# A change to a kernel

A Trainium2 kernel in raw Bass. Each change is traced through the code before it is run; then its result is given, and at the end why.

## The inputs

From the reference program:

~~~python
kernel_name = 'mk_flamingo_gated_d1_seqx_r8_9eaa69'
~~~

The reference program's inputs, by name, type and shape:

~~~text
x: float32 [64, 64, 256]
ctx_2048: float32 [64, 64, 256]
g_xattn: float32 [1]
g_ffn: float32 [1]
L0_ffn_gate_w: float32 [32, 256]
L0_ffn_bias_corr: float32 [32]
L0_ffn_up_w: float32 [32, 128, 256]
L0_ffn_down_w: float32 [32, 256, 128]
L0_ffn_shared_up_w: float32 [512, 256]
L0_ffn_shared_down_w: float32 [256, 512]
~~~

## The kernel

This version passes the check below. Parts that the changes do not touch are left out, as marked.

~~~python
import numpy as np
import concourse.bass as bass
from concourse import mybir
from contextlib import ExitStack
def gated_xattn_moe_block(nc, x, ctx_rows, ctx_cols, gates, gate_w, bias, shared_up, shared_down, expert_w, out):
    fp32, bf16, u32, i32 = mybir.dt.float32, mybir.dt.bfloat16, mybir.dt.uint32, mybir.dt.int32
    ALU, ACT, AX = mybir.AluOpType, mybir.ActivationFunctionType, mybir.AxisListType
    P = 128
    D = 256
    S = 64
    E, G, K = 32, 8, 4
    EG = E // G
    TOKENS = x.shape[0] * P * x.shape[2] // D
    TILES = TOKENS // P
    J = 4
    GROUPS = TILES // J
    TG = J * P
    HS = 512
    HC = HS // P
    DC = D // P
    ROW = D + E
    EPS = 1e-5
    ROUTED_SCALE = 2.5
    BIG, LOW = 3.0e38, -3.0e38
    RING = 4
    BEFORE_EXPERTS = 3
    EARLY = 2
    FILL = 1, 4, 2, 2, 2
    tok_rows = nc.dram_tensor("tok_rows", (TOKENS + P, ROW), fp32, kind="Internal").ap()
    ctx = ExitStack()
    with ctx:
        def sb(name, shape, dt=fp32):
            return ctx.enter_context(nc.sbuf_tensor(name, shape, dt))
        def sem(name):
            return ctx.enter_context(nc.semaphore(name))
        def wait(eng, semaphore, value):
            if not isinstance(value, int) or value > 0:
                eng.wait_ge(semaphore, value)
        def wait_apart(eng, semaphore, value):
            eng.wait_ge(semaphore, value)
            eng.sem_inc(waits_carried, 1)
        def span(first, end, step):
            return first, end - step + 1, step
        ident = sb("ident", [P, P])
        tri = sb("tri", [P, P], bf16)
        ones = sb("ones", [P, P], bf16)
        slot_col = sb("slot_col", [P, 1])
        spare_col = sb("spare_col", [P, 1])
        slot_row = sb("slot_row", [P, P])
        restart = sb("restart", [P, E, TILES])
        plus_minus = sb("plus_minus", [1, 2])
        minus_half = sb("minus_half", [P, J])
        zeros = sb("zeros", [P, ROW])
        biasb = sb("biasb", [P, E])
        gin = sb("gin", [P, 2])
        tg = sb("tg", [P, 2])
        wscale = sb("wscale", [P, 1])
        gwT = sb("gwT", [P, DC, E])
        suT = sb("suT", [P, DC, HS])
        sdT = sb("sdT", [P, HC, D])
        rows_all = sb("rows_all", [P, TILES, D])
        c4 = [sb(f"c4_{i}", [P, J, D]) for i in range(2)]
        ct4 = [sb(f"ct4_{i}", [P, J, DC, P]) for i in range(2)]
# ... lines 64 to 90 left out
        group_sel = sb("group_sel", [P, J * G])
        masked = sb("masked", [P, J * G, EG])
        exp_in = sb("exp_in", [P, J, E + K])
        exp_top = sb("exp_top", [P, J, 8])
        exp_rep = sb("exp_rep", [P, J, 8])
        exp_out = sb("exp_out", [P, J, E + K])
        picked = sb("picked", [P, J, E])
        pick_sum = sb("pick_sum", [P, J])
        pick_inv = sb("pick_inv", [P, J])
        sel_all = sb("sel_all", [P, TILES, E], bf16)
        relu_h = [sb(f"relu_h_{i}", [P, TG]) for i in range(2)]
        hT = sb("hT", [P, HC, TG])
        upto = sb("upto", [P, E, TILES])
        picks = sb("picks", [P, E, TILES])
        marks = sb("marks", [P, 8, 4], bf16)
        slot_marks = sb("slot_marks", [P, E, 4])
        rank_half = sb("rank_half", [P, E])
        in_sign = sb("in_sign", [P, E])
        rank = sb("rank", [P, E])
        bounds = sb("bounds", [P, 2, 8])
        from_lo = q4[0][:, 0, :, :].rearrange("p j (k q) -> p (j k) q", q=P)
        onehot = sb("onehot", [P, 8, P], bf16)
        prefix = sb("prefix", [P, 8, P], bf16)
        compared = sig_all[:, :, :, :, :].rearrange("p i b c d -> p (i b c d)").bitcast(bf16).rearrange("p (e t) -> p e t", t=P)
        in_tile = sb("in_tile", [P, E])
        tok_a = sb("tok_a", [P, E])
# ... lines 117 to 126 left out
        psum = ctx.enter_context(nc.psum_tensor("psum", [P, 8 * 512], fp32))
        bank = [psum[:, 512 * i:512 * i + 512] for i in range(8)]
        logits = [psum[:, 1024 * i:1024 * i + 1024] for i in range(2)]
        waits_carried = sem("waits_carried")
        params_loaded = sem("params_loaded")
# ... lines 132 to 137 left out
        q_zeroed = sem("q_zeroed")
        consts_ready = sem("consts_ready")
        zeros_ready = sem("zeros_ready")
        marks_ready = sem("marks_ready")
# ... lines 142 to 148 left out
        sig_ready = sem("sig_ready")
        pv_ready = sem("pv_ready")
        x1_ready = sem("x1_ready")
        stats2_ready = sem("stats2_ready")
        rstd2_ready = sem("rstd2_ready")
        xn_ready = sem("xn_ready")
        xt_in_psum = sem("xt_in_psum")
        xt_ready = sem("xt_ready")
        gate_ready = sem("gate_ready")
        scores_ready = sem("scores_ready")
        routed = sem("routed")
        x1_stored = [sem(f"x1_stored_{i}") for i in range(2)]
        rows_stored = [sem(f"rows_stored_{i}") for i in range(2)]
        dve_self = sem("dve_self")
        totals_ready = sem("totals_ready")
        prefix_ready = sem("prefix_ready")
        scan_ready = sem("scan_ready")
        bounds_in_psum = sem("bounds_in_psum")
        onehot_ready = sem("onehot_ready")
        prefix_copied = sem("prefix_copied")
        counts_ready = sem("counts_ready")
        tables_set = sem("tables_set")
        totals_copied = sem("totals_copied")
        bounds_copied = sem("bounds_copied")
        slot_bases_ready = sem("slot_bases_ready")
        slot_marks_in_psum = sem("slot_marks_in_psum")
        slot_marks_read = sem("slot_marks_read")
        ranks_ready = sem("ranks_ready")
        counted_dve = sem("counted_dve")
        counted_act = sem("counted_act")
        table_ready = sem("table_ready")
        up_ready = sem("up_ready")
        relu_done = sem("relu_done")
        h_ready = sem("h_ready")
        y_ready = sem("y_ready")
# ... lines 184 to 198 left out
        def nth(b, par):
            return b - par
        @block.sync
        def _(sp):
            def tiles(b):
                return rows_all[:, bass.ds(b * J, J), :]
            def load_x(b, par):
                sp.dma_start(tiles(b).rearrange("p j d -> p (j d)"), x[bass.ds(b, 1)].rearrange("g p f -> p (g f)")).then_inc(x_loaded[par], 16)
            def load_ctx_rows(b, par):
                sp.dma_start(c4[par][:, :, :].rearrange("p j d -> p (j d)"), ctx_rows[bass.ds(b, 1)].rearrange("g p f -> p (g f)")).then_inc(ctx_loaded[par], 16)
            def load_ctx_cols(b, par):
                sp.dma_start(ct4[par][:, :, :, :].rearrange("p j c d -> p (j c d)"), ctx_cols[bass.ds(b, 1)].rearrange("g p f -> p (g f)")).then_inc(ctx_loaded[par], 16)
            load_x(0, 0)
            sp.dma_start(gin[:, :], gates).then_inc(params_loaded, 16)
            load_ctx_rows(0, 0)
            load_ctx_cols(0, 0)
            sp.dma_start(biasb[:, :], bias).then_inc(params_loaded, 16)
            sp.dma_start(gwT[:, :, :].rearrange("p c e -> p (c e)"), gate_w).then_inc(params_loaded, 16)
            load_x(1, 1)
            load_ctx_rows(1, 1)
            load_ctx_cols(1, 1)
            sp.wait_ge(zeros_ready, 1)
            sp.dma_start(tok_rows[TOKENS:TOKENS + P], zeros[:, :]).then_inc(dump_rows_zeroed, 16)
            sp.dma_start(out[TOKENS:TOKENS + P], zeros[:, 0:D]).then_inc(dump_rows_zeroed, 16)
            sp.dma_start(suT[:, :, :].rearrange("p c e -> p (c e)"), shared_up).then_inc(shared_loaded, 16)
            sp.dma_start(sdT[:, :, :].rearrange("p c e -> p (c e)"), shared_down).then_inc(shared_loaded, 16)
            def store_x1(b, par):
                sp.wait_ge(x1_ready, J * b + J)
                sp.dma_start(out_groups[bass.ds(b, 1)].rearrange("g p j d -> p (g j) d"), tiles(b)).then_inc(x1_stored[par], 16)
            def store_rows(b, par):
                sp.wait_ge(routed, b + 1)
                sp.dma_start(tok_groups[bass.ds(b, 1)].rearrange("g p j d -> p (g j) d"), rows[par][:, :, :]).then_inc(rows_stored[par], 16)
            def step(s, h, live):
                now, prev, prev2 = live
                if now and (not isinstance(s, int) or s + 2 < GROUPS):
                    sp.wait_ge(stats1_ready, s + 1)
                    load_x(s + 2, h)
                if prev:
                    if not isinstance(s, int) or s + 1 < GROUPS:
                        sp.wait_ge(logits_ready, J * s)
                        load_ctx_rows(s + 1, 1 - h)
                        sp.wait_ge(pv_ready, J * s)
                        load_ctx_cols(s + 1, 1 - h)
                    store_x1(s - 1, 1 - h)
                if prev2:
                    store_rows(s - 2, h)
            step(0, 0, (True, False, False))
            step(1, 1, (True, True, False))
            with sp.Fori(*span(2, GROUPS - 2, 2)) as s:
                for h in range(2):
                    step(s + h, h, (True, True, True))
            step(GROUPS - 2, 0, (True, True, True))
            step(GROUPS - 1, 1, (True, True, True))
            step(GROUPS, 0, (False, True, True))
            step(GROUPS + 1, 1, (False, False, True))
            def load_weights(e, r):
                sp.dma_start(wring[r][:, :], expert_w[bass.ds(e, 1)].rearrange("e p f -> p (e f)")).then_inc(weights_loaded[r], 16)
            for r in range(RING):
                load_weights(r, r)
            with sp.Fori(*span(0, E - RING, RING)) as e0:
                for r in range(RING):
                    sp.wait_ge(ye_in_psum, e0 + r + 1)
                    load_weights(e0 + r + RING, r)
        @block.gpsimd
        def _(pool):
            pool.memset(zeros[:, :], 0.0).then_inc(zeros_ready, 1)
            pool.memset(ident[:, :], 0.0).then_inc(pool_self, 1)
            pool.memset(minus_half[:, :], -0.5).then_inc(pool_self, 1)
            pool.wait_ge(pool_self, 2)
            pool.affine_select(out=ident[:, :], in_=ident[:, :], compare_op=ALU.not_equal, fill=1.0, base=0,
                               pattern=[[-1, P]], channel_multiplier=1).then_inc(consts_ready, 1)
            pool.memset(ones[:, :], 1.0).then_inc(consts_ready, 1)
            pool.memset(plus_minus[:, 0:1], 1.0).then_inc(consts_ready, 1)
            pool.wait_ge(consts_ready, 2)
            pool.affine_select(out=tri[:, :], in_=ones[:, :], compare_op=ALU.is_ge, fill=0.0, base=0,
                               pattern=[[1, P]], channel_multiplier=-1).then_inc(consts_ready, 1)
            pool.iota(slot_col[:, :], pattern=[[0, 1]], base=0, channel_multiplier=1,
                      allow_small_or_imprecise_dtypes=True).then_inc(consts_ready, 1)
            pool.iota(slot_row[:, :], pattern=[[1, P]], base=0, channel_multiplier=0,
                      allow_small_or_imprecise_dtypes=True).then_inc(consts_ready, 1)
            def norm1(b, par):
                wait_apart(pool, stats1_ready, b + 1)
                pool.tensor_scalar(ve1[:, :], mv1[par][:, :, 1], EPS, None, op0=ALU.add).then_inc(norm1_self, 1)
                pool.tensor_scalar(neg1[:, :], mv1[par][:, :, 0], -1.0, None, op0=ALU.mult).then_inc(norm1_self, 1)
                pool.wait_ge(norm1_self, 3 * b + 2)
                pool.tensor_tensor(rstd1[par][:, :], ve1[:, :], minus_half[:, :], ALU.pow).then_inc(norm1_self, 1)
                pool.wait_ge(norm1_self, 3 * b + 3)
                pool.tensor_tensor(shift1[par][:, :], neg1[:, :], rstd1[par][:, :], ALU.mult).then_inc(rstd1_ready, 1)
            def norm2(b, par):
                wait_apart(pool, stats2_ready, b + 1)
                pool.tensor_scalar(ve2[:, :], mv2[par][:, :, 1], EPS, None, op0=ALU.add).then_inc(norm2_self, 1)
                pool.wait_ge(norm2_self, b + 1)
                pool.tensor_tensor(rstd2[par][:, :], ve2[:, :], minus_half[:, :], ALU.pow).then_inc(rstd2_ready, 1)
            norm1(0, 0)
            pool.memset(plus_minus[:, 1:2], -1.0).then_inc(tables_set, 1)
            pool.iota(spare_col[:, :], pattern=[[0, 1]], base=TOKENS, channel_multiplier=1,
                      allow_small_or_imprecise_dtypes=True).then_inc(tables_set, 1)
            pool.memset(restart[:, :, :], 1.0).then_inc(tables_set, 1)
            pool.memset(marks[:, :, :], 1.0).then_inc(tables_set, 1)
            pool.wait_ge(tables_set, 4)
            pool.memset(restart[:, :, 0:1], 0.0).then_inc(tables_set, 1)
            for q in range(4):
                pool.wait_ge(tables_set, 5 + q)
                pool.iota(marks[32 * q:32 * q + 32, :, 1], pattern=[[0, 8]], base=0, channel_multiplier=1,
                          allow_small_or_imprecise_dtypes=True).then_inc(tables_set, 1)
            pool.wait_ge(tables_set, 9)
            with pool.Fori(*span(0, GROUPS - 2, 2)) as b:
                for h in range(2):
                    norm1(b + h + 1, 1 - h)
                    norm2(b + h, h)
            norm1(GROUPS - 1, 1)
            norm2(GROUPS - 2, 0)
            norm2(GROUPS - 1, 1)
            def gather(e, r):
                pool.tensor_copy(slot_tok[:, r % 8:r % 8 + 1], tok_id[:, bass.ds(e, 1)]).then_inc(index_copied, 1)
                wait_apart(pool, index_copied, e + 1)
                pool.indirect_dma_start(xe[r % RING][:, :], None, tok_rows,
                                        bass.IndirectOffsetOnAxis(ap=slot_tok[:, r % 8:r % 8 + 1], axis=0)).then_inc(gathered[r % RING], 16)
            def scatter(e, r):
                wait_apart(pool, ye_ready, e + 1)
                pool.indirect_dma_start(out, bass.IndirectOffsetOnAxis(ap=slot_tok[:, r % 8:r % 8 + 1], axis=0),
                                        y_e[r % 2][:, :], None, compute_op=ALU.add).then_inc(scattered, 16)
            pool.wait_ge(table_ready, 1)
            pool.wait_ge(dump_rows_zeroed, 32)
# ... lines 323 to 327 left out
            def add_shared(n):
                wait(pool, y_kept, J * n + J)
                pool.dma_start(out_groups[n], rows_all[:, n * J:n * J + J, :], accum_op=ALU.add).then_inc(shared_added, 16)
            for n in range(EARLY):
                add_shared(n)
            pool.wait_ge(shared_added, 16 * EARLY)
            def slots(e0, last_):
                for r in range(8):
                    scatter(e0 + r, r)
                    if not (last_ and r >= 8 - RING):
                        gather(e0 + r + RING, r + RING)
                    wait_apart(pool, scattered, 16 * e0 + 16 * (r + 1))
# ... lines 340 to 346 left out
        def _(act):
            act.wait_ge(params_loaded, 48)
            nc.scalar.activation(tg[:, :], gin[:, :], ACT.Tanh).then_inc(tanh_ready, 1)
            def normed_queries(b, par, j):
                if j == 0:
                    act.wait_ge(rstd1_ready, b + 1)
                for k in range(2):
                    own_rows = slice(S * k, S * k + S)
                    last = nc.scalar.activation(q4[par][own_rows, k, j, :], rows_all[own_rows, bass.ds(b * J + j, 1), :].rearrange("p t d -> p (t d)"),
                                                ACT.Identity, bias=shift1[par][own_rows, j:j + 1], scale=rstd1[par][own_rows, j:j + 1])
                last.then_inc(q_ready, 1)
            def sigmoid(s, j):
                t = s * J + j
                act.wait_ge(logits_ready, t + 1)
                wait(act, pv_ready, t - 1)
                nc.scalar.activation(sig[j % 2][:, :, :, :].rearrange("p b c m -> p (b c m)"), logits[j % 2], ACT.Sigmoid,
                                     scale=float(S) ** -0.5).then_inc(sig_ready, 1)
            def copy_xt(b, par, dc):
                act.wait_ge(xt_in_psum, 2 * b + dc + 1)
                nc.scalar.copy(xt4[par][:, dc, :], bank[6][:, :])
                nc.scalar.copy(xt_all[:, dc, bass.ds(b * TG, TG)], bank[6][:, :]).then_inc(xt_ready, 1)
            def score(b, par):
                act.wait_ge(gate_ready, b + 1)
                nc.scalar.activation(scores[par][:, :, :].rearrange("p j e -> p (j e)"), bank[7][:, 0:J * E],
                                     ACT.Sigmoid).then_inc(scores_ready, 1)
# ... lines 372 to 394 left out
            def relu(n, c):
                u = HC * n + c
                act.wait_ge(up_ready, u + 1)
                wait(act, h_ready, u - 1)
                nc.scalar.activation(relu_h[c % 2][:, :], bank[c % 2][:, :], ACT.Relu).then_inc(relu_done, 1)
            def square(n, c):
                act.wait_ge(relu_done, HC * n + c + 1)
                nc.scalar.activation(hT[:, c, :], relu_h[c % 2][:, :], ACT.Square).then_inc(h_ready, 1)
            def down_tile(n, j):
                t = J * n + j
                act.wait_ge(y_ready, t + 1)
                nc.scalar.activation(rows_all[:, bass.ds(t, 1), :].rearrange("p t d -> p (t d)"), bank[2 + j % 2][:, 0:D],
                                     ACT.Copy, scale=tg[:, 1:2]).then_inc(y_kept, 1)
            def piece(n, k):
                if k < HC - 2:
                    relu(n, k + 2)
                    square(n, k + 2)
                elif k < HC:
                    if n + 1 < GROUPS if isinstance(n, int) else True:
                        relu(n + 1, k - (HC - 2))
                else:
                    down_tile(n, k - HC)
                    if k == 2 * HC - 1 and (n + 1 < GROUPS if isinstance(n, int) else True):
                        square(n + 1, 0)
                        square(n + 1, 1)
            for j in range(J):
                normed_queries(0, 0, j)
            step(0, 0, (True, False, False))
            step(1, 1, (True, True, False))
            with act.Fori(*span(2, GROUPS - 2, 2)) as s:
                for h in range(2):
                    step(s + h, h, (True, True, True))
# ... lines 427 to 429 left out
            def follow(count):
                for _ in range(count):
                    n, k = pieces.pop(0)
                    if (n, k) == (0, HC):
                        for par in range(2):
                            act.wait_ge(x1_stored[par], 16 * GROUPS // 2)
                    piece(n, k)
            score(GROUPS - 2, 0)
            for c in range(2):
                relu(0, c)
                square(0, c)
            copy_xt(GROUPS - 1, 1, 0)
            copy_xt(GROUPS - 1, 1, 1)
            follow(FILL[0])
            score(GROUPS - 1, 1)
            follow(FILL[1])
            act.wait_ge(totals_ready, 1)
            nc.scalar.copy(picks[:, :, TILES // 2:TILES], bank[5][:, :].rearrange("p (i e) -> p e i", e=E)).then_inc(totals_copied, 1)
            act.wait_ge(prefix_ready, 1)
            for half in range(2):
                last = nc.scalar.copy(prefix[:, 4 * half:4 * half + 4, :].rearrange("p k q -> p (k q)"), bank[6 + half][:, :])
            last.then_inc(prefix_copied, 1)
            follow(FILL[2] + FILL[3])
            for r in range(2):
                if r == 0:
                    act.wait_ge(ranks_ready, 1)
                for i, q in ((1, 2), (3, 3)):
                    act.wait_ge(counts_ready, 4 * r + i + 1)
                    for k in range(4):
                        e = 16 * r + 4 * k + q
                        last = nc.scalar.activation(compared[:, e, :], bank[4 + q][:, k * P:k * P + P], ACT.Sign,
                                                    scale=-1.0, bias=rank_half[:, e:e + 1], accum_out=in_sign[:, e:e + 1])
                    last.then_inc(counted_act, 1)
                follow(FILL[4] if r == 0 else len(pieces))
            with act.Fori(BEFORE_EXPERTS, GROUPS - 1) as n:
                for k in range(8):
                    piece(n, k)
            for k in range(8):
                piece(GROUPS - 1, k)
        @block.tensor
        def _(pe):
            pe.wait_ge(consts_ready, 6)
            def qk(s, h, j):
                t = s * J + j
                if j == 0:
                    pe.wait_ge(ctx_loaded[h], 16 * nth(s, h) + 32)
                pe.wait_ge(q_ready, t + 1)
                wait(pe, sig_ready, t - 1)
                for half in range(DC):
                    for b in range(2):
                        last = nc.tensor.matmul(bank[2 * (j % 2) + b][:, half * D:half * D + D],
                                                q4[h][:, b, j, half * P:half * P + P], c4[h][:, j, :],
                                                start=True, stop=True)
                last.then_inc(logits_ready, 1)
            def pv(s, h, j):
                t = s * J + j
                pe.wait_ge(sig_ready, t + 1)
                wait(pe, x1_ready, t - 1)
                for half in range(DC):
                    for b in range(2):
                        last = nc.tensor.matmul(bank[4 + j % 2][S * b:S * b + S, 0:D],
                                                ct4[h][:, j, half, S * b:S * b + S], sig[j % 2][:, b, half, :],
                                                start=(half == 0), stop=(half == DC - 1))
                last.then_inc(pv_ready, 1)
            def transpose_rows(b, par, dc):
                pe.wait_ge(xn_ready, b + 1)
                wait(pe, xt_ready, 2 * b + dc)
                for j in range(J):
                    last = nc.tensor.transpose(bank[6][:, j * P:j * P + P], rows[par][:, j, dc * P:dc * P + P], ident[:, :])
                last.then_inc(xt_in_psum, 1)
            def gate(b, par):
                pe.wait_ge(xt_ready, 2 * b + 2)
                for j in range(J):
                    for dc in range(DC):
                        last = nc.tensor.matmul(bank[7][:, j * E:j * E + E], xt4[par][:, dc, j * P:j * P + P],
                                                gwT[:, dc, :], start=(dc == 0), stop=(dc == DC - 1))
                last.then_inc(gate_ready, 1)
# ... lines 507 to 514 left out
                if now:
                    qk(s, h, 1)
                    pv(s, h, 0)
                    qk(s, h, 2)
                    pv(s, h, 1)
                if prev:
                    transpose_rows(s - 1, 1 - h, 0)
                if now:
                    qk(s, h, 3)
                    pv(s, h, 2)
                if prev:
                    transpose_rows(s - 1, 1 - h, 1)
            def totals():
                pe.wait_ge(routed, GROUPS)
                pe.wait_ge(pv_ready, TILES)
                for half in range(2):
                    lo = half * (TILES // 2)
                    last = nc.tensor.matmul(bank[4 + half][:, :], ones[:, :],
                                            sel_all[:, lo:lo + TILES // 2, :].rearrange("p i e -> p (i e)"), start=True, stop=True)
                last.then_inc(totals_ready, 1)
                pe.wait_ge(xt_ready, 2 * GROUPS)
                for k in range(8):
                    for q in range(4):
                        last = nc.tensor.matmul(bank[6 + k // 4][32 * q:32 * q + 32, (k % 4) * P:(k % 4) * P + P],
                                                sel_all[:, :, 4 * k + q], tri[:, :], start=True, stop=True,
                                                tile_position=(0, 32 * q))
                last.then_inc(prefix_ready, 1)
            def bounds_up():
                pe.wait_ge(scan_ready, 1)
                for k in range(8):
                    row = upto[0:1, 4 * k:4 * k + 4, :].rearrange("p e i -> p (e i)")
                    own_row = picks[0:1, 4 * k:4 * k + 4, :].rearrange("p e i -> p (e i)")
                    nc.tensor.matmul(bank[4][:, k:k + 1], row, plus_minus[0:1, 0:1], start=True, stop=False)
                    nc.tensor.matmul(bank[4][:, k:k + 1], own_row, plus_minus[0:1, 1:2], start=False, stop=True)
                    last = nc.tensor.matmul(bank[4][:, 8 + k:9 + k], row, plus_minus[0:1, 0:1], start=True, stop=True)
                last.then_inc(bounds_in_psum, 1)
            def slot_tiles():
                pe.wait_ge(onehot_ready, 1)
                pe.wait_ge(slot_bases_ready, 1)
                pe.wait_ge(prefix_copied, 1)
                for e in range(E):
                    q, k = e % 4, e // 4
                    last = nc.tensor.matmul(bank[4 + q][:, 4 * k:4 * k + 4], onehot[32 * q:32 * q + 32, k, :],
                                            marks[32 * q:32 * q + 32, k, :], start=True, stop=True, tile_position=(32 * q, 0))
                last.then_inc(slot_marks_in_psum, 1)
            def counts(r):
                if r == 0:
                    pe.wait_ge(slot_marks_read, 1)
                for i, q in enumerate((0, 2, 1, 3)):
                    if r == 1:
                        pe.wait_ge(counted_act if q >= 2 else counted_dve, 1 + q % 2)
                    for k in range(4):
                        kk = 4 * r + k
                        last = nc.tensor.matmul(bank[4 + q][:, k * P:k * P + P], onehot[32 * q:32 * q + 32, kk, :],
                                                prefix[32 * q:32 * q + 32, kk, :], start=True, stop=True,
                                                tile_position=(32 * q, 0))
                    last.then_inc(counts_ready, 1)
            def up_chunk(n, c):
                u = HC * n + c
                wait(pe, relu_done, u - 1)
                for dc in range(DC):
                    last = nc.tensor.matmul(bank[c % 2][:, :], suT[:, dc, c * P:c * P + P],
                                            xt_all[:, dc, bass.ds(n * TG, TG)], start=(dc == 0), stop=(dc == DC - 1))
                last.then_inc(up_ready, 1)
            def down_tile(n, j):
                t = J * n + j
                pe.wait_ge(h_ready, HC * n + HC)
                wait(pe, y_kept, t - 1)
                for c in range(HC):
                    last = nc.tensor.matmul(bank[2 + j % 2][:, 0:D], hT[:, c, j * P:j * P + P], sdT[:, c, :],
                                            start=(c == 0), stop=(c == HC - 1))
                last.then_inc(y_ready, 1)
            def shared_piece(n, k):
                if k < HC - 2:
                    up_chunk(n, k + 2)
                elif k < HC:
                    if n + 1 < GROUPS if isinstance(n, int) else True:
                        up_chunk(n + 1, k - (HC - 2))
                else:
                    down_tile(n, k - HC)
            def rows_T(e, r):
                pe.wait_ge(gathered[r % RING], 16 * ((e - r % RING) // RING) + 16 if isinstance(e, int) else 4 * (e - r % RING) + 16)
                wait(pe, xeT_ready, e)
                for dc in range(DC):
                    last = nc.tensor.transpose(bank[4][:, dc * P:dc * P + P], xe[r % RING][:, dc * P:dc * P + P], ident[:, :])
                last.then_inc(xe_in_psum, 1)
            def expert_up(e, r):
                pe.wait_ge(weights_loaded[r % RING], 16 * ((e - r % RING) // RING) + 16 if isinstance(e, int) else 4 * (e - r % RING) + 16)
                pe.wait_ge(xeT_ready, e + 1)
                wait(pe, he_ready, e)
                for dc in range(DC):
                    last = nc.tensor.matmul(bank[5][:, 0:P], wring[r % RING][:, dc * P:dc * P + P], xeT[r % 2][:, dc, :],
                                            start=(dc == 0), stop=(dc == DC - 1))
                last.then_inc(he_in_psum, 1)
            def expert_down(e, r):
                pe.wait_ge(he_ready, e + 1)
                wait(pe, ye_ready, e)
                nc.tensor.matmul(bank[6][:, 0:D], h_e[r % 2][:, :], wring[r % RING][:, D:2 * D],
                                 start=True, stop=True).then_inc(ye_in_psum, 1)
            pe.wait_ge(params_loaded, 48)
            pe.wait_ge(q_zeroed, 4)
            step(0, 0, (True, False, False))
            step(1, 1, (True, True, False))
            with pe.Fori(*span(2, GROUPS, 2)) as s:
                for h in range(2):
                    step(s + h, h, (True, True, True))
            pieces = [(n, k) for n in range(BEFORE_EXPERTS) for k in range(8)]
            def fill(count):
                for _ in range(count):
                    shared_piece(*pieces.pop(0))
            pe.wait_ge(shared_loaded, 32)
            pv(GROUPS - 1, 1, J - 1)
            gate(GROUPS - 2, 0)
            pe.wait_ge(sig_ready, TILES)
            up_chunk(0, 0)
            up_chunk(0, 1)
            transpose_rows(GROUPS - 1, 1, 0)
            transpose_rows(GROUPS - 1, 1, 1)
            fill(FILL[0])
            gate(GROUPS - 1, 1)
            fill(FILL[1])
            pe.wait_ge(tables_set, 9)
            totals()
            fill(FILL[2])
            bounds_up()
            fill(FILL[3])
            slot_tiles()
            counts(0)
            fill(FILL[4])
            counts(1)
            fill(len(pieces))
            rows_T(0, 0)
            def slots(n, e0, first, last_):
                for k in range(8):
                    e = e0 + k
                    expert_up(e, k)
                    if not (last_ and k == 7):
                        rows_T(e + 1, k + 1)
                    if not (first and k == 0):
                        expert_down(e - 1, k + 7)
                    shared_piece(n, k)
            slots(BEFORE_EXPERTS, 0, True, False)
            with pe.Fori(BEFORE_EXPERTS + 1, BEFORE_EXPERTS + 3) as n:
                slots(n, n * 8 - BEFORE_EXPERTS * 8, False, False)
            slots(BEFORE_EXPERTS + 3, E - 8, False, True)
            expert_down(E - 1, 7)
            for n in range(BEFORE_EXPERTS + 4, GROUPS):
# ... lines 662 to 664 left out
        def _(dve):
            V = nc.vector
            class Own:
                def __init__(self):
                    self.base, self.n = 0, 0
                def mark(self, instruction):
                    instruction.then_inc(dve_self, 1)
                    self.n += 1
                def wait(self):
                    dve.wait_ge(dve_self, self.base + self.n)
                def wait_apart(self):
                    wait_apart(dve, dve_self, self.base + self.n)
            own = Own()
            for par in range(2):
# ... lines 679 to 685 left out
            def tile(t, part=slice(0, P)):
                return rows_all[part, bass.ds(t, 1), :].rearrange("p t d -> p (t d)")
            def norm1_stats(b, par):
                wait_apart(dve, x_loaded[par], 8 * nth(b, par) + 16)
                for j in range(J):
                    own.mark(V.bn_stats(stats1[par][:, j, :], tile(b * J + j)))
                own.wait_apart()
                for j in range(J):
                    last = V.bn_aggr(mv1[par][:, j, :], stats1[par][:, j, :])
                last.then_inc(stats1_ready, 1)
            def residual(s, h, j):
                t = s * J + j
                dve.wait_ge(pv_ready, t + 1)
                V.scalar_tensor_tensor(tile(t), bank[4 + j % 2][:, 0:D], tg[:, 0:1], tile(t),
                                       op0=ALU.mult, op1=ALU.add).then_inc(x1_ready, 1)
                wait_apart(dve, x1_ready, t + 1)
                own.mark(V.bn_stats(stats2[:, j, :], tile(t)))
                if j == J - 1:
                    own.wait_apart()
                    for k in range(J):
                        last = V.bn_aggr(mv2[h][:, k, :], stats2[:, k, :])
                    last.then_inc(stats2_ready, 1)
            def norm2_apply(b, par):
                dve.wait_ge(rstd2_ready, b + 1)
                if not isinstance(b, int) or b >= 2:
                    dve.wait_ge(rows_stored[par], 8 * nth(b, par))
                    dve.wait_ge(xt_in_psum, 2 * b - 2)
                for j in range(J):
                    last = V.tensor_scalar(rows[par][:, j, 0:D], tile(b * J + j), mv2[par][:, j, 0:1], rstd2[par][:, j:j + 1],
                                           op0=ALU.subtract, op1=ALU.mult)
                last.then_inc(xn_ready, 1)
            def do(instruction):
                own.mark(instruction)
                own.wait()
            def route_groups(b, par):
                dve.wait_ge(scores_ready, b + 1)
                sc = scores[par]
                do(V.tensor_tensor(biased[:, :, :], sc[:, :, :], biasb[:, :].unsqueeze(1).to_broadcast([P, J, E]), ALU.add))
                bv = biased[:, :, :].rearrange("p j (g a b) -> p (j g) a b", g=G, a=2)
                own.mark(V.tensor_tensor(pair_hi[:, :, :], bv[:, :, :, 0], bv[:, :, :, 1], ALU.max))
                do(V.tensor_tensor(pair_lo[:, :, :], bv[:, :, :, 0], bv[:, :, :, 1], ALU.min))
                own.mark(V.tensor_tensor(top1[:, :], pair_hi[:, :, 0], pair_hi[:, :, 1], ALU.max))
                own.mark(V.tensor_tensor(mid[:, :], pair_hi[:, :, 0], pair_hi[:, :, 1], ALU.min))
                do(V.tensor_tensor(top2[:, :], pair_lo[:, :, 0], pair_lo[:, :, 1], ALU.max))
                do(V.tensor_tensor(mid[:, :], mid[:, :], top2[:, :], ALU.max))
                own.mark(V.tensor_tensor(group_in[:, :, 0:G], top1[:, :].rearrange("p (j g) -> p j g", g=G),
                                         mid[:, :].rearrange("p (j g) -> p j g", g=G), ALU.add))
            def route_masks(b, par):
                own.wait_apart()
                for j in range(J):
                    own.mark(V.max(group_top[:, j, :], group_in[:, j, 0:G]))
                own.wait()
                own.mark(V.tensor_copy(group_rep[:, :, 0:K], group_top[:, :, 0:K]))
                own.wait_apart()
                for j in range(J):
                    own.mark(V.match_replace(group_out[:, j, :], group_rep[:, j, :], group_in[:, j, :], BIG))
                own.wait()
                do(V.tensor_scalar(group_sel[:, :].rearrange("p (j g) -> p j g", g=G), group_out[:, :, 0:G], BIG / 2, None, op0=ALU.is_ge))
                do(V.tensor_tensor(masked[:, :, :], biased[:, :, :].rearrange("p j (g a) -> p (j g) a", g=G),
                                   group_sel[:, :].unsqueeze(2).to_broadcast([P, J * G, EG]), ALU.mult))
                own.mark(V.tensor_scalar(exp_in[:, :, 0:E], masked[:, :, :].rearrange("p (j g) a -> p j (g a)", j=J), 0.0, None, op0=ALU.add))
            def route_experts(b, par):
                sc = scores[par]
                own.wait_apart()
                for j in range(J):
                    own.mark(V.max(exp_top[:, j, :], exp_in[:, j, 0:E]))
                own.wait()
                own.mark(V.tensor_copy(exp_rep[:, :, 0:K], exp_top[:, :, 0:K]))
                own.wait_apart()
                for j in range(J):
                    own.mark(V.match_replace(exp_out[:, j, :], exp_rep[:, j, :], exp_in[:, j, :], BIG))
                own.wait()
                own.mark(V.tensor_scalar(sel_all[:, bass.ds(b * J, J), :], exp_out[:, :, 0:E], BIG / 2, None, op0=ALU.is_ge))
                do(V.scalar_tensor_tensor(picked[:, :, :], exp_out[:, :, 0:E], BIG / 2, sc[:, :, :], op0=ALU.is_ge, op1=ALU.mult))
                do(V.tensor_reduce(pick_sum[:, :], picked[:, :, :], AX.X, ALU.add))
                do(V.tensor_scalar(pick_sum[:, :], pick_sum[:, :], 1e-20, None, op0=ALU.add))
                do(V.reciprocal(pick_inv[:, :], pick_sum[:, :]))
                do(V.tensor_scalar(pick_inv[:, :], pick_inv[:, :], wscale[:, 0:1], None, op0=ALU.mult))
                V.tensor_tensor(rows[par][:, :, D:ROW], picked[:, :, :], pick_inv[:, :].unsqueeze(2).to_broadcast([P, J, E]),
                                ALU.mult).then_inc(routed, 1)
            def step(s, h, live):
                now, prev, prev2 = live
# ... lines 768 to 787 left out
            dve.wait_ge(tanh_ready, 1)
            own.mark(V.tensor_scalar(wscale[:, :], tg[:, 1:2], ROUTED_SCALE, None, op0=ALU.mult))
            step(0, 0, (True, False, False))
            step(1, 1, (True, True, False))
            PER_STEP = 43
            start = own.n
            with dve.Fori(*span(2, GROUPS - 2, 2)) as s:
                own.base, own.n = (s - 2) * PER_STEP + start, 0
                for h in range(2):
                    step(s + h, h, (True, True, True))
                assert own.n == 2 * PER_STEP, own.n
            own.base, own.n = 0, start + (GROUPS - 4) * PER_STEP
            step(GROUPS - 2, 0, (True, True, True))
            step(GROUPS - 1, 1, (True, True, True))
            residual(GROUPS - 1, 1, J - 1)
            norm2_apply(GROUPS - 1, 1)
            for b in range(GROUPS - 2, GROUPS):
                route_groups(b, b % 2)
                route_masks(b, b % 2)
                route_experts(b, b % 2)
            dve.wait_ge(consts_ready, 6)
            dve.wait_ge(tables_set, 9)
            dve.wait_ge(totals_ready, 1)
            own.mark(V.tensor_copy(picks[:, :, 0:TILES // 2], bank[4][:, :].rearrange("p (i e) -> p e i", e=E)))
            own.wait()
            dve.wait_ge(totals_copied, 1)
            V.tensor_tensor_scan(upto[:, :, :].rearrange("p e i -> p (e i)"), restart[:, :, :].rearrange("p e i -> p (e i)"),
                                 picks[:, :, :].rearrange("p e i -> p (e i)"), 0.0, ALU.mult, ALU.add).then_inc(scan_ready, 1)
            dve.wait_ge(bounds_in_psum, 1)
            V.tensor_copy(bounds[:, :, :].rearrange("p h k -> p (h k)"), bank[4][:, 0:16]).then_inc(bounds_copied, 1)
            dve.wait_ge(bounds_copied, 1)
            V.tensor_scalar(marks[:, :, 0], bounds[:, 0, :], 255.0, None, op0=ALU.min).then_inc(slot_bases_ready, 1)
            slotb = slot_row[:, :].unsqueeze(1).to_broadcast([P, 8, P])
            do(V.tensor_tensor(from_lo[:, :, :], slotb, bounds[:, 0, :].unsqueeze(2).to_broadcast([P, 8, P]), ALU.is_ge))
            for k in range(8):
                last = V.scalar_tensor_tensor(onehot[:, k, :], slot_row[:, :], bounds[:, 1, k:k + 1], from_lo[:, k, :],
                                              op0=ALU.is_lt, op1=ALU.mult)
            last.then_inc(onehot_ready, 1)
            dve.wait_ge(slot_marks_in_psum, 1)
            V.tensor_copy(slot_marks[:, :, :].rearrange("p (k q) m -> p k q m", q=4),
                          psum[:, 4 * 512:8 * 512].rearrange("p (q f) -> p q f", q=4)[:, :, 0:E].rearrange("p q (k m) -> p k q m", m=4)
                          ).then_inc(slot_marks_read, 1)
            dve.wait_ge(slot_marks_read, 1)
            base_of, tile_of, filled = slot_marks[:, :, 0], slot_marks[:, :, 1], slot_marks[:, :, 2]
            do(V.tensor_scalar(rank[:, :], base_of, -1.0, slot_col[:, 0:1], op0=ALU.mult, op1=ALU.add))
            V.tensor_scalar(rank_half[:, :], rank[:, :], 0.5, None, op0=ALU.add).then_inc(ranks_ready, 1)
            do(V.tensor_scalar(tok_c[:, :], filled, -1.0, 1.0, op0=ALU.mult, op1=ALU.add))
            do(V.tensor_scalar(tok_c[:, :], tok_c[:, :], spare_col[:, 0:1], None, op0=ALU.mult))
            do(V.scalar_tensor_tensor(tok_b[:, :], tile_of, float(P), tok_c[:, :], op0=ALU.mult, op1=ALU.add))
            for r in range(2):
                for i, q in ((0, 0), (2, 1)):
# ... lines 839 to 848 left out
            do(V.tensor_tensor(tok_a[:, :], in_tile[:, :], filled, ALU.mult))
            V.tensor_tensor(tok_id[:, :], tok_a[:, :], tok_b[:, :], ALU.add).then_inc(table_ready, 1)
            def copy_rows_T(e, r):
                dve.wait_ge(xe_in_psum, e + 1)
                wait(dve, he_in_psum, e - 1)
                V.tensor_copy(xeT[r % 2][:, :, :].rearrange("p c s -> p (c s)"), bank[4][:, 0:D]).then_inc(xeT_ready, 1)
            def hidden(e, r):
                dve.wait_ge(he_in_psum, e + 1)
                V.tensor_scalar(relu_e[:, :], bank[5][:, 0:P], 0.0, None, op0=ALU.max).then_inc(he_read, 1)
                dve.wait_ge(he_read, e + 1)
                wait(dve, ye_in_psum, e - 1)
                V.tensor_tensor(h_e[r % 2][:, :], relu_e[:, :], relu_e[:, :], ALU.mult).then_inc(he_ready, 1)
            def weigh(e, r):
                dve.wait_ge(ye_in_psum, e + 1)
                wait(dve, scattered, 16 * (e - 1))
                V.tensor_scalar(y_e[r % 2][:, :], bank[6][:, 0:D], xe[r % RING][:, bass.ds(e + D, 1)], None,
                                op0=ALU.mult).then_inc(ye_ready, 1)
            def slots(e0, first, last_):
                for k in range(8):
                    e = e0 + k
                    hidden(e, k)
                    if not (last_ and k == 7):
                        copy_rows_T(e + 1, k + 1)
                    if not (first and k == 0):
                        weigh(e - 1, k + 7)
# ... lines 874 to 879 left out
_INS = ("x", "ctx_rows", "ctx_cols", "gates", "gate_w", "bias", "shared_up", "shared_down", "expert_w")
def kernel(x, ctx_2048, g_xattn, g_ffn, L0_ffn_gate_w, L0_ffn_bias_corr, L0_ffn_up_w, L0_ffn_down_w,
# ... lines 882 to 886 left out
    B, S, D = x.shape
    E, H, _ = L0_ffn_up_w.shape
    def groups(a):
        return arr(a.reshape(-1, 4, 128, D).transpose(0, 2, 1, 3).reshape(-1, 128, 4 * D))
    def cols(w):
        w = np.asarray(w)
        return arr(w.T.reshape(-1, 128, w.shape[0]).transpose(1, 0, 2).reshape(128, -1))
# ... lines 894 to 908 left out
    aps = [nc.dram_tensor(n, arrays[n].shape, mybir.dt.float32, kind="ExternalInput").ap() for n in _INS]
    out = nc.dram_tensor("out", (B * S + 128, D), mybir.dt.float32, kind="ExternalOutput").ap()
# ... lines 911 to 914 left out
~~~

## The check

Each version is built for the chip and then run in the instruction-level simulator with its race detector on. The run must end, and the outputs must be finite and agree with the reference within bounds. A version can fail by a data race, a semaphore race, a deadlock, NaN or inf, wrong values, a read of memory that it has not written, or a refusal by the build. The simulator fills memory that was never written with NaN and refuses most reads of bytes that still belong to an earlier tile.

## Change 1, to the kernel above

~~~diff
--- before.py
+++ after.py
@@ -25,7 +25,7 @@
     RING = 4
     BEFORE_EXPERTS = 3
     EARLY = 2
-    FILL = 1, 4, 2, 2, 2
+    FILL = 1, 4, 1, 2, 1
     tok_rows = nc.dram_tensor("tok_rows", (TOKENS + P, ROW), fp32, kind="Internal").ap()
     ctx = ExitStack()
     with ctx:
@@ -47,8 +47,7 @@
         slot_col = sb("slot_col", [P, 1])
         spare_col = sb("spare_col", [P, 1])
         slot_row = sb("slot_row", [P, P])
-        restart = sb("restart", [P, E, TILES])
-        plus_minus = sb("plus_minus", [1, 2])
+        block_tri = sb("block_tri", [P, P], bf16)
         minus_half = sb("minus_half", [P, J])
         zeros = sb("zeros", [P, ROW])
         biasb = sb("biasb", [P, E])
@@ -100,8 +99,7 @@
         sel_all = sb("sel_all", [P, TILES, E], bf16)
         relu_h = [sb(f"relu_h_{i}", [P, TG]) for i in range(2)]
         hT = sb("hT", [P, HC, TG])
-        upto = sb("upto", [P, E, TILES])
-        picks = sb("picks", [P, E, TILES])
+        tile_picks = sb("tile_picks", [P, 8], bf16)
         marks = sb("marks", [P, 8, 4], bf16)
         slot_marks = sb("slot_marks", [P, E, 4])
         rank_half = sb("rank_half", [P, E])
@@ -160,15 +158,13 @@
         x1_stored = [sem(f"x1_stored_{i}") for i in range(2)]
         rows_stored = [sem(f"rows_stored_{i}") for i in range(2)]
         dve_self = sem("dve_self")
-        totals_ready = sem("totals_ready")
+        tile_picks_ready = sem("tile_picks_ready")
         prefix_ready = sem("prefix_ready")
-        scan_ready = sem("scan_ready")
         bounds_in_psum = sem("bounds_in_psum")
         onehot_ready = sem("onehot_ready")
         prefix_copied = sem("prefix_copied")
         counts_ready = sem("counts_ready")
         tables_set = sem("tables_set")
-        totals_copied = sem("totals_copied")
         bounds_copied = sem("bounds_copied")
         slot_bases_ready = sem("slot_bases_ready")
         slot_marks_in_psum = sem("slot_marks_in_psum")
@@ -268,7 +264,6 @@
             pool.affine_select(out=ident[:, :], in_=ident[:, :], compare_op=ALU.not_equal, fill=1.0, base=0,
                                pattern=[[-1, P]], channel_multiplier=1).then_inc(consts_ready, 1)
             pool.memset(ones[:, :], 1.0).then_inc(consts_ready, 1)
-            pool.memset(plus_minus[:, 0:1], 1.0).then_inc(consts_ready, 1)
             pool.wait_ge(consts_ready, 2)
             pool.affine_select(out=tri[:, :], in_=ones[:, :], compare_op=ALU.is_ge, fill=0.0, base=0,
                                pattern=[[1, P]], channel_multiplier=-1).then_inc(consts_ready, 1)
@@ -290,18 +285,17 @@
                 pool.wait_ge(norm2_self, b + 1)
                 pool.tensor_tensor(rstd2[par][:, :], ve2[:, :], minus_half[:, :], ALU.pow).then_inc(rstd2_ready, 1)
             norm1(0, 0)
-            pool.memset(plus_minus[:, 1:2], -1.0).then_inc(tables_set, 1)
+            pool.affine_select(out=block_tri[:, :].rearrange("p (q i) -> p q i", i=TILES),
+                               in_=tri[:, :].rearrange("p (q i) -> p q i", i=TILES), compare_op=ALU.is_ge, fill=0.0, base=0,
+                               pattern=[[-TILES, 4], [0, TILES]], channel_multiplier=1).then_inc(tables_set, 1)
             pool.iota(spare_col[:, :], pattern=[[0, 1]], base=TOKENS, channel_multiplier=1,
                       allow_small_or_imprecise_dtypes=True).then_inc(tables_set, 1)
-            pool.memset(restart[:, :, :], 1.0).then_inc(tables_set, 1)
             pool.memset(marks[:, :, :], 1.0).then_inc(tables_set, 1)
-            pool.wait_ge(tables_set, 4)
-            pool.memset(restart[:, :, 0:1], 0.0).then_inc(tables_set, 1)
             for q in range(4):
-                pool.wait_ge(tables_set, 5 + q)
+                pool.wait_ge(tables_set, 3 + q)
                 pool.iota(marks[32 * q:32 * q + 32, :, 1], pattern=[[0, 8]], base=0, channel_multiplier=1,
                           allow_small_or_imprecise_dtypes=True).then_inc(tables_set, 1)
-            pool.wait_ge(tables_set, 9)
+            pool.wait_ge(tables_set, 7)
             with pool.Fori(*span(0, GROUPS - 2, 2)) as b:
                 for h in range(2):
                     norm1(b + h + 1, 1 - h)
@@ -443,8 +437,6 @@
             follow(FILL[0])
             score(GROUPS - 1, 1)
             follow(FILL[1])
-            act.wait_ge(totals_ready, 1)
-            nc.scalar.copy(picks[:, :, TILES // 2:TILES], bank[5][:, :].rearrange("p (i e) -> p e i", e=E)).then_inc(totals_copied, 1)
             act.wait_ge(prefix_ready, 1)
             for half in range(2):
                 last = nc.scalar.copy(prefix[:, 4 * half:4 * half + 4, :].rearrange("p k q -> p (k q)"), bank[6 + half][:, :])
@@ -468,7 +460,7 @@
                 piece(GROUPS - 1, k)
         @block.tensor
         def _(pe):
-            pe.wait_ge(consts_ready, 6)
+            pe.wait_ge(consts_ready, 5)
             def qk(s, h, j):
                 t = s * J + j
                 if j == 0:
@@ -524,14 +516,8 @@
                     pv(s, h, 2)
                 if prev:
                     transpose_rows(s - 1, 1 - h, 1)
-            def totals():
+            def prefixes():
                 pe.wait_ge(routed, GROUPS)
-                pe.wait_ge(pv_ready, TILES)
-                for half in range(2):
-                    lo = half * (TILES // 2)
-                    last = nc.tensor.matmul(bank[4 + half][:, :], ones[:, :],
-                                            sel_all[:, lo:lo + TILES // 2, :].rearrange("p i e -> p (i e)"), start=True, stop=True)
-                last.then_inc(totals_ready, 1)
                 pe.wait_ge(xt_ready, 2 * GROUPS)
                 for k in range(8):
                     for q in range(4):
@@ -540,14 +526,8 @@
                                                 tile_position=(0, 32 * q))
                 last.then_inc(prefix_ready, 1)
             def bounds_up():
-                pe.wait_ge(scan_ready, 1)
-                for k in range(8):
-                    row = upto[0:1, 4 * k:4 * k + 4, :].rearrange("p e i -> p (e i)")
-                    own_row = picks[0:1, 4 * k:4 * k + 4, :].rearrange("p e i -> p (e i)")
-                    nc.tensor.matmul(bank[4][:, k:k + 1], row, plus_minus[0:1, 0:1], start=True, stop=False)
-                    nc.tensor.matmul(bank[4][:, k:k + 1], own_row, plus_minus[0:1, 1:2], start=False, stop=True)
-                    last = nc.tensor.matmul(bank[4][:, 8 + k:9 + k], row, plus_minus[0:1, 0:1], start=True, stop=True)
-                last.then_inc(bounds_in_psum, 1)
+                pe.wait_ge(tile_picks_ready, 1)
+                nc.tensor.matmul(bank[4][:, 0:8], block_tri[:, :], tile_picks[:, :], start=True, stop=True).then_inc(bounds_in_psum, 1)
             def slot_tiles():
                 pe.wait_ge(onehot_ready, 1)
                 pe.wait_ge(slot_bases_ready, 1)
@@ -633,8 +613,8 @@
             fill(FILL[0])
             gate(GROUPS - 1, 1)
             fill(FILL[1])
-            pe.wait_ge(tables_set, 9)
-            totals()
+            pe.wait_ge(tables_set, 7)
+            prefixes()
             fill(FILL[2])
             bounds_up()
             fill(FILL[3])
@@ -805,16 +785,13 @@
                 route_groups(b, b % 2)
                 route_masks(b, b % 2)
                 route_experts(b, b % 2)
-            dve.wait_ge(consts_ready, 6)
-            dve.wait_ge(tables_set, 9)
-            dve.wait_ge(totals_ready, 1)
-            own.mark(V.tensor_copy(picks[:, :, 0:TILES // 2], bank[4][:, :].rearrange("p (i e) -> p e i", e=E)))
-            own.wait()
-            dve.wait_ge(totals_copied, 1)
-            V.tensor_tensor_scan(upto[:, :, :].rearrange("p e i -> p (e i)"), restart[:, :, :].rearrange("p e i -> p (e i)"),
-                                 picks[:, :, :].rearrange("p e i -> p (e i)"), 0.0, ALU.mult, ALU.add).then_inc(scan_ready, 1)
+            dve.wait_ge(consts_ready, 5)
+            dve.wait_ge(tables_set, 7)
+            dve.wait_ge(prefix_ready, 1)
+            V.tensor_copy(tile_picks[:, :], psum[:, 6 * 512:8 * 512].rearrange("p (k q) -> p k q", q=P)[:, :, P - 1]).then_inc(tile_picks_ready, 1)
             dve.wait_ge(bounds_in_psum, 1)
-            V.tensor_copy(bounds[:, :, :].rearrange("p h k -> p (h k)"), bank[4][:, 0:16]).then_inc(bounds_copied, 1)
+            V.tensor_copy(bounds[:, 1, :], bank[4][:, 0:8])
+            V.tensor_tensor(bounds[:, 0, :], bank[4][:, 0:8], tile_picks[:, :], ALU.subtract).then_inc(bounds_copied, 1)
             dve.wait_ge(bounds_copied, 1)
             V.tensor_scalar(marks[:, :, 0], bounds[:, 0, :], 255.0, None, op0=ALU.min).then_inc(slot_bases_ready, 1)
             slotb = slot_row[:, :].unsqueeze(1).to_broadcast([P, 8, P])
~~~

### Trace

1. The diff in order, without judgement.
 - `FILL` goes from 1, 4, 2, 2, 2 to 1, 4, 1, 2, 1.
 - `restart`, `plus_minus`, `upto` and `picks` go. `block_tri` [P, P] bf16 and `tile_picks` [P, 8] bf16 come in.
 - Semaphores `totals_ready`, `scan_ready` and `totals_copied` go. `tile_picks_ready` comes in.
 - Pool: one `consts_ready` increment is dropped. `tables_set` is renumbered. `block_tri` is an affine_select of `tri`.
 - Act: the copy of bank 5 into `picks` goes, with its wait.
 - PE: `consts_ready` wait becomes 5. `totals` becomes `prefixes` without the `pv_ready` wait and the bank 4/5 matmuls. `bounds_up` is one matmul into bank 4, columns 0:8.
 - DVE: reads banks 6 and 7 into `tile_picks`, then builds `bounds` from bank 4.

2. Sizes. `sel_all[:, :, 4 * k + q]` has TILES columns and lands on 32 partitions, so TILES = 32, TOKENS = 4096, GROUPS = 8. SBUF shrinks: three 4 KiB buffers leave and 272 bytes per partition arrive, so space closes.

3. `consts_ready`: ident 1, ones 2, tri 3, slot_col 4, slot_row 5. PE and DVE wait for 5. The pool's `wait_ge(consts_ready, 2)` before `tri` now counts exactly ident and ones. All increments come from one engine.

4. `tables_set`: block_tri 1, spare_col 2, marks memset 3. The loop waits for 3, 4, 5, 6 and the iotas raise it to 7. Each `marks[..., 1]` iota follows the memset it overwrites. Pool, PE and DVE wait for 7, which covers `block_tri` and `marks`.

5. Is `tri` complete when the pool reads it for `block_tri`? No wait names `consts_ready` 3 there, and the Trainium skill (GPSIMD Engine Reference) warns that consecutive Pool instructions are no barrier between the cores. Between the two stands `norm1(0, 0)`, with `pool.wait_ge(norm1_self, 3 * b + 3)`, which is 3. That value needs the `rstd1` instruction, issued after `tri`, to finish on all cores. A core reaches it only after finishing its share of `tri`. The read is therefore ordered, and it also stays on its own partitions.

6. Values of `block_tri`. `tri[p, m]` keeps 1 where m - p >= 0. The new select keeps it where p - 32*q >= 0, with m = 32q + i. For m = 37, q = 1: p from 32 to 37 remain. For m = 0: p = 0 only. For m = 127: p from 96 to 127. That is an inclusive prefix inside each block of 32. The sliced view [P, 4, 32] matches the pattern counts 4 and 32.

7. Values of `tile_picks`. `prefixes` writes expert 4k+q, tile i, to partition 32q+i, columns k*128 to k*128+127, from column 3072 of `psum`. The view `(k q)` with q=P taken at P - 1 picks column 127 of each k. `tri[:, 127]` is all ones, so this is the number of picks in tile i, at most 128 and exact in bf16. The k = 3 element is bank 6 column 511, and k = 4 is bank 7 column 127. Both lie in matmul output that `prefix_ready` covers.

8. `bounds_up`: out[32q+i, k] sums tiles 0..i of expert 4k+q. The old code put `upto` on the same partition because the flattened row was (e i), and the scan restarted at i = 0. Old columns 8:16 held the inclusive bound (half 1), columns 0:8 the bound less the tile's own picks (half 0). The new `bounds[:, 1, :]` is inclusive and `bounds[:, 0, :]` subtracts `tile_picks`. They agree, exactly in fp32.

9. Operand legality. The matmul takes two bf16 operands over 128 partitions and writes fp32 to one bank. The subtract has one PSUM input and one bf16 SBUF input, which the vector engine converts on load, with fp32 output in SBUF. The `tile_picks` copy only reads PSUM, so its bf16 output is unaffected by the PSUM write-width rule. Nothing is refused here.

10. First-write checks. `tile_picks` is written by DVE, then PE waits for `tile_picks_ready`. DVE's own later read follows `bounds_in_psum`, which PE raises only after that wait. `bounds[:, 1, :]` has no increment of its own, but the next DVE instruction raises `bounds_copied`. The Trainium skill's TensorE page calls the vector queue strict FIFO. Does the later completion cover the earlier one? `bn_aggr` uses the same last-increment form for its readers, and DVE waits for `bounds_copied` before any `bounds` read. No printed path reads half 1 earlier.

11. Bank 4 after the loss of `wait_ge(pv_ready, TILES)`. PE's own `pv` writes precede in matmul order. DVE's `residual` reads of banks 4 and 5 each end in `x1_ready`, which DVE waits on before going on. `bounds_up` follows `tile_picks_ready`, later on DVE still. The write-after-read closes. Next, `slot_tiles` waits for `slot_bases_ready`, after both `bounds` reads of bank 4, and for `prefix_copied`, after Act's reads of banks 6 and 7. DVE's read of those banks precedes `tile_picks_ready`.

12. Banks 6 and 7 before `prefixes`. Bank 6 is guarded by `xt_ready` 16. Bank 7's last score read leads to `scores_ready`, DVE routing and `routed` 8. Both waits remain.

13. Reads at the same time. Act waits for `prefix_ready` and copies `bank[6 + half]`. DVE waits for `prefix_ready` and reads banks 6 and 7. Nothing orders these two. The bytes are only read by both, so there is no changing value and no data race in the plain sense. The Trainium skill (PSUM page) states that on silicon even read against read on one bank and quadrant raises `PSUM_COLLISION` and can return wrong data. The old code kept these engines on separate banks (`bank[4]` for DVE, `bank[5]` for Act). This is a true hazard on the chip. Whether the race detector counts two reads is not settled by the code. A detector built on conflicting accesses needs one write. This remains the open risk.

14. `FILL` and progress. Both engines consume the same list.
 - PE does 1 + 4 pieces, ending with (0, 4), then `prefixes`. Act does the same five and waits for `prefix_ready`.
 - PE piece (0, 5) needs `y_kept` 0. `bounds_up` needs only DVE, which needs only `prefix_ready`.
 - Pieces (0, 6) and (0, 7) need `y_kept` 1 and 2. Act reaches 2 in its next three pieces, since `y_ready` 2 came from (0, 5).
 - `slot_tiles` needs the DVE chain and `prefix_copied`, which Act raises before those pieces.
 - Piece (1, 0) is `up_chunk(1, 2)`, u = 6, needing `relu_done` 5. By (0, 3) Act has done six.
 - `counts(1)` needs `counted_act` from round 0, which Act raises before its piece (1, 0). The other 15 pieces come through `len(pieces)` on both sides.
 No cycle appears.

15. Aliases. `from_lo` overlays `q4[0]`. DVE writes it after `bounds_in_psum`, later in PE order than every `qk`. `compared` overlays `sig_all`; its printed Act writes follow `counts_ready`, after every `pv`. Removing `own.mark` for `picks` lowers `own.n` consistently for later waits. The lines partly left out (117 to 126, 839 to 848) are not judged.

16. Weighing. Counts, values, first writes and progress close. The riskiest new access is the DVE read of banks 6 and 7 beside Act's copy. Its data is protected from the earlier write by `dve.wait_ge(prefix_ready, 1)` and from the next write by `tile_picks_ready`, but no line separates it from Act's read. The forecast is a pass, with a bank conflict as the main alternative.

Verdict before the run: it passes the check (chance of passing: 73 in 100).

### Result

The version failed with a data race.

~~~text
PsumBankConflict: PSUM bank conflict (core 0): Activation READ(psum) and the earlier DVE READ(psum) both use PSUM bank 6, partitions 0-31, and nothing orders them: the earlier instruction is DVE instruction #490 and engine Activation is only synchronized with DVE instructions through #489.
Prior Instruction I-3206 : DVE TensorCopy wait:S[prefix_ready]>=1 out=[dt.bfloat16@tile_picks_set:[[8, 128], [1, 8]]] in=[dt.float32@psum_set+3199:[[4096, 128], [128, 8]]]  update:S[tile_picks_ready]++1
Current Instruction I-1046 : ACT TensorCopy wait:S[prefix_ready]>=1 out=[dt.bfloat16@prefix_set:[[1024, 128], [1, 512]]] in=[dt.float32@psum_set+3072:[[4096, 128], [1, 512]]] 
~~~

## Trying a fix

Step 13 found this: the prior DVE instruction #490 starts at `psum` column 3199 (3072 + 127, bank 6), and Act's copy starts at 3072; both wait only for `prefix_ready`. Act must wait for `tile_picks_ready`, which also covers bank 7 and implies `prefix_ready`.

~~~diff
--- before.py
+++ after.py
@@ -438,5 +438,5 @@
             score(GROUPS - 1, 1)
             follow(FILL[1])
-            act.wait_ge(prefix_ready, 1)
+            act.wait_ge(tile_picks_ready, 1)
             for half in range(2):
                 last = nc.scalar.copy(prefix[:, 4 * half:4 * half + 4, :].rearrange("p k q -> p (k q)"), bank[6 + half][:, :])
~~~

The increment comes with completion of the DVE read, so both Act copies follow it. No cycle appears: DVE reaches that read from `prefix_ready` and scores that Act has already issued, and `bounds_up` waits for DVE alone. `slot_tiles` still waits for `prefix_copied`. The remaining risk is a later conflict hidden by this stop, for instance in left-out lines; the printed accesses to banks 4 to 7 appear ordered. Chance of passing: 88 in 100.

The patched version passed the check.

The run confirms that waiting for `tile_picks_ready` removes the reported conflict and that no hidden fault follows in the simulator; the patched version was not run on a chip. This cures the fault: the DVE read spans both banks and ends before either Act copy starts. It gives up the overlap of the two engines' reads there, and keeps the rest of the change.

## Why change 1 failed

The Trainium skill's PSUM page decides it: two engines may not use one bank and 32-partition quadrant at once, reads against reads included, and disjoint columns do not help. Before the change DVE read `bank[4]` while Act read `bank[5]` and then banks 6 and 7, so this pair did not exist. On a chip, overlapping accesses give `PSUM_COLLISION`, status 1004 and mostly wrong read data.

The trace in hindsight. Step 13 found the exact pair and the page's rule, then went wrong with "The bytes are only read by both, so there is no changing value and no data race in the plain sense" and "A detector built on conflicting accesses needs one write". The second was assumed. The rule that the step itself cites includes read against read, and the check counts such a pair as a data race. Two waits on one semaphore value with no order between the copies were there to see before the run. Step 16 then ranked an unordered pair below a pass.

To carry over. When a change gives an engine a new access to a PSUM bank, a read or a write, look for a wait or a chain of waits that orders it against every other engine's access to the same bank and quadrant, reads included. Two engines released by the same semaphore value are not ordered against each other by it.
